# A change to a kernel

A Trainium2 kernel in Tile for eight cores. Each change is traced through the code before it is run; then its result is given, and at the end why.

## The inputs

From the reference program:

~~~python
kernel_name = 'mk_pixart_seq_d1_seqx_r4_af85eb'
~~~

The reference program's inputs, by name, type and shape, before any split over the cores:

~~~text
x: bfloat16 [4, 512, 256]
cond_1024: bfloat16 [4, 256]
ctx_1024: bfloat16 [4, 1601, 256]
L0_xcond_w_ada: bfloat16 [256, 2304]
L0_xcond_b_ada: bfloat16 [2304]
L0_xcond_w_qkv: bfloat16 [256, 768]
L0_xcond_b_qkv: bfloat16 [768]
L0_xcond_w_so: bfloat16 [256, 256]
L0_xcond_b_so: bfloat16 [256]
L0_xcond_w_q: bfloat16 [256, 256]
L0_xcond_b_q: bfloat16 [256]
L0_xcond_w_kv: bfloat16 [256, 512]
L0_xcond_b_kv: bfloat16 [512]
L0_xcond_w_co: bfloat16 [256, 256]
L0_xcond_b_co: bfloat16 [256]
L0_xcond_w_m1: bfloat16 [256, 2048]
L0_xcond_b_m1: bfloat16 [2048]
L0_xcond_w_m2: bfloat16 [1024, 256]
L0_xcond_b_m2: bfloat16 [256]
~~~

## The kernel

This version passes the check below. Parts that the changes do not touch are left out, as marked.

~~~python
from concourse import bass, mybir
from concourse.masks import make_identity
A = mybir.AluOpType
AF = mybir.ActivationFunctionType
ET = mybir.EngineType
F = mybir.dt.float32
B = mybir.dt.bfloat16
H = mybir.dt.float16
X = mybir.AxisListType.X
C = 256
HID = 1024
LC = 1601
NKT = 13
EPS = 1e-6
CSZ = [100] * 15 + [101]
SPL = [(0, 400), (400, 400), (800, 400), (1200, 401)]
MSC = 256.0
def input_shard_spec():
    bb = ("core_a", "core_b")
    return {
        "x": (bb, None, None),
        "cond_1024": (bb, None),
        "ctx_1024": (bb, None, None),
    }
def kernel(tc, ins, outs):
# ... lines 26 to 30 left out
    W = {k[len("L0_xcond_"):]: v for k, v in ins.items() if k.startswith("L0_xcond_")}
    with tc.sbuf_pool(name="const", bufs=1) as cp, \
# ... lines 33 to 36 left out
        def sbank(dt=F, n=512):
            return psS.tile([128, n if dt == F else 2 * n], dt, name="sb_", tag="S")
# ... lines 39 to 42 left out
        xt = cp.tile([128, 2, C], B, name="xt")
        condc = cp.tile([128, 2], B, name="condc")
        wada = cp.tile([128, 2, 9 * C], B, name="wada")
        wada_v = W["w_ada"][:, :].rearrange("(k p) n -> p k n", p=128)
        brow = cp.tile([96, 128], B, name="brow")
        nc.gpsimd.memset(brow[:], 0.0)
        rows = {}
        def brl(eng, key, ap, r0, n):
            eng.dma_start(out=brow[r0:r0 + n, :], in_=ap.rearrange("(r p) -> r p", p=128))
            rows[key] = r0
        def wload(name, eng, kk):
            n = W[name].shape[1]
            t = cp.tile([128, kk, n], B, name=name)
            eng.dma_start(out=t[:], in_=W[name][:, :].rearrange("(k p) n -> p k n", p=128))
            return t
        rv = lambda ap: ap.rearrange("(o n) -> o n", o=1)
        rowv = cp.tile([1, 9 * C], B, name="rowv")
# ... lines 60 to 67 left out
        ctxs = cp.tile([128, NKT, C], B, name="ctxs")
# ... lines 69 to 90 left out
        bm1r = cp.tile([128, 128], B, name="bm1r")
# ... lines 92 to 97 left out
        mhalf = cp.tile([128, 1], F, name="mhalf")
        nc.vector.memset(mhalf[:], -0.5)
        zt = cp.tile([128, 512], B, name="zt")
        nc.vector.memset(zt[:], 0.0)
        warm = cp.tile([128, 1], F, name="warm")
        nc.scalar.activation(out=warm[:], in_=mhalf[:], func=AF.Exp)
        ident = cp.tile([128, 128], B, name="ident")
        make_identity(nc, ident[:])
        wsq, wsk, wqp, wkp = [cp.tile([128, 2, 16, 32], B, name=nm) for nm in ("wsq", "wsk", "wqp", "wkp")]
        for t in (wsq, wsk, wkp, wqp):
            nc.vector.memset(t[:], 0.0)
        onesr = cp.tile([128, 128], B, name="onesr")
        nc.vector.memset(onesr[:], 1.0)
        onesb = cp.tile([8, 128], B, name="onesb")
        nc.vector.memset(onesb[:], 0.0)
        nc.vector.memset(onesb[:].rearrange("a (j e) -> a j e", e=32)[:, :, 16:19], 1.0)
        sqrow, skrow, cqrow = [cp.tile([128, 4, 128], B, name=nm) for nm in ("sqrow", "skrow", "cqrow")]
# ... lines 115 to 117 left out
        t3s = cp.tile([128, 16, 32], H, name="t3s")
        nc.vector.memset(t3s[:], 0.0)
        svs = []
        for i in range(2):
            sv = cp.tile([128, 16, 17], B, name=f"sv{i}")
            nc.vector.memset(sv[:, :, 16:17], 1.0)
            svs.append(sv)
        cqz = [cp.tile([128, 4, 4, 128], B, name=f"cqz{i}") for i in range(2)]
        kT = cp.tile([128, 4, NKT * 128], B, name="kT")
        Vc = cp.tile([128, NKT, 16, 17], B, name="Vc")
        nident = cp.tile([128, 128], B, name="nident")
        t3b = [cp.tile([128, 4, 32], B, name=f"t3_{i}") for i in range(2)]
        qz = [[cp.tile([128, 128], B, name=f"qz{j}{e}") for e in range(2)] for j in range(4)]
        nc.vector.memset(cqz[0][:], 0.0)
        nc.vector.memset(kT[:, :, LC:], 0.0)
        identh = cp.tile([128, 128], H, name="identh")
        ind = cp.tile([128, 16, 128], B, name="ind")
        nc.vector.tensor_copy(out=identh[:], in_=ident[:])
        def const_pool():
            nc.gpsimd.memset(Vc[:, :, :, 16:17], 1.0)
            nc.gpsimd.tensor_scalar(out=nident[:], in0=ident[:], scalar1=-1.0, scalar2=0.0, op0=A.mult, op1=A.add)
            nc.gpsimd.memset(cqrow[:], 0.0)
            nc.gpsimd.memset(bz[:], 0.0)
            for t in t3b:
                nc.gpsimd.memset(t[:], 0.0)
            for j in range(4):
                for t in qz[j]:
                    nc.gpsimd.memset(t[:], 0.0)
        def padw(t, src, scale, eng):
            eng.tensor_scalar(out=t[:, :, :, 0:16], in0=src.rearrange("p k (h d) -> p k h d", d=16),
                              scalar1=scale, scalar2=0.0, op0=A.mult, op1=A.add)
        bcol = cp.tile([128, 96], F, name="bcol")
        bcolb = cp.tile([128, 96], B, name="bcolb")
        ce = cp.tile([128, 2], F, name="ce")
        csil = cp.tile([128, 2], B, name="csil")
        csb = cp.tile([128, 2, 128], B, name="csb")
        mc = cp.tile([128, 18], F, name="mc")
        def bias_cols(lo, hi):
            def f():
                bT = sbank(B)
                nc.tensor.transpose(bT[:, lo:hi], brow[lo:hi, :], ident[lo:hi, lo:hi])
                nc.vector.tensor_copy(out=bcol[:, lo:hi], in_=bT[:, lo:hi])
                nc.vector.tensor_copy(out=bcolb[:, lo:hi], in_=bT[:, lo:hi])
            return f
        def dummy(n):
            po = psO.tile([128, 512], F, name="pw", tag="O")
            for _ in range(n):
                nc.tensor.matmul(po[:], lhsT=zt[:, 0:128], rhs=zt[:], start=True, stop=True)
        def bias_ones():
            oT_ = sbank(B)
            nc.tensor.transpose(oT_[:, 0:8], onesb[:], ident[0:8, 0:8])
            r = rows["ck"]
            nc.vector.tensor_tensor(out=bcol[:, r:r + 4], in0=bcol[:, r:r + 4], in1=oT_[:, 0:4], op=A.add)
        def cond_silu():
            nc.scalar.activation(out=ce[:], in_=condc[:], func=AF.Exp, scale=-1.0)
            nc.vector.tensor_scalar(out=ce[:], in0=ce[:], scalar1=1.0, scalar2=None, op0=A.add)
            nc.vector.reciprocal(out=ce[:], in_=ce[:])
            nc.vector.tensor_tensor(out=csil[:], in0=ce[:], in1=condc[:], op=A.mult)
            nc.gpsimd.tensor_copy(out=csb[:], in_=csil[:].unsqueeze(2).to_broadcast([128, 2, 128]))
        def ada_cols(lo, hi):
            pm = sbank()
            for c in range(lo, hi):
                for k in range(2):
                    nc.tensor.matmul(pm[:, c:c + 1], lhsT=wada[:, k, c * 128:(c + 1) * 128],
                                     rhs=csil[:, k:k + 1], start=(k == 0), stop=(k == 1))
            nc.vector.tensor_tensor(out=mc[:, lo:hi], in0=pm[:, lo:hi], in1=bcol[:, lo:hi], op=A.add)
            nc.vector.tensor_scalar(out=mc[:, lo + 2:hi], in0=mc[:, lo + 2:hi], scalar1=1.0, scalar2=None, op0=A.add)
        gB = cp.tile([128, 3, C], B, name="gB")
        browg = cp.tile([1, 3, C], B, name="browg")
        wsog = cp.tile([128, 2, C], B, name="wsog")
        wcog = cp.tile([128, 2, C], B, name="wcog")
        wm2g = cp.tile([128, 8, C], B, name="wm2g")
        bz = cp.tile([128, C], B, name="bz")
        def gate_stages(gi, src, t, kk, key):
            o = 3 * gi + 2
            st = {}
            def a():
                pg = sbank()
                for k in range(2):
                    nc.tensor.matmul(pg[:, 0:C], lhsT=csb[:, k, :], rhs=wada[:, k, o * C:(o + 1) * C],
                                     start=(k == 0), stop=False)
                nc.tensor.matmul(pg[:, 0:C], lhsT=onesr[0:1, :], rhs=rowv[0:1, (3 + gi) * C:(4 + gi) * C], start=False, stop=True)
                nc.scalar.copy(out=gB[:, gi, :], in_=pg[:, 0:C])
            def mul(k):
                def f():
                    nc.gpsimd.tensor_tensor(out=t[:, k:k + 2, :], in0=src[:, k:k + 2, :],
                                            in1=gB[:, gi:gi + 1, :].to_broadcast([128, 2, C]), op=A.mult)
                return f
            def b():
                nc.gpsimd.tensor_tensor(out=browg[0:1, gi, :] if gi < 2 else bz[0:1, :], in0=rowv[0:1, gi * C:(gi + 1) * C],
                                        in1=gB[0:1, gi, :], op=A.mult)
            def c():
                pr = sbank()
                for k in range(2):
                    nc.tensor.matmul(pr[0:1, 0:C], lhsT=bcolb[:, rows[key] + k:rows[key] + k + 1], rhs=t[:, k, :],
                                     start=(k == 0), stop=(k == 1))
                nc.vector.tensor_tensor(out=browg[0:1, gi, :], in0=browg[0:1, gi, :], in1=pr[0:1, 0:C], op=A.add)
            return [a] + [mul(k) for k in range(0, kk, 2)] + [b] + ([c] if key is not None else [])
        def ln_stages(src, i, ci, hT, fast=False):
            st = {}
            def a():
                s6 = wp.tile([128, 6], F, name="st")
                mv = wp.tile([128, 2], F, name="mv")
                rs = wp.tile([128, 1], F, name="rs")
                nc.vector.bn_stats(out=s6[:], in_=src[:, i, :])
                nc.vector.bn_aggr(out=mv[:], in_=s6[:])
                if fast:
                    nc.vector.tensor_scalar(out=rs[:], in0=mv[:, 1:2], scalar1=EPS, scalar2=None, op0=A.add)
                else:
                    nc.gpsimd.tensor_scalar(out=rs[:], in0=mv[:, 1:2], scalar1=EPS, scalar2=1.0, op0=A.add, op1=A.mult)
                nc.gpsimd.tensor_tensor(out=rs[:], in0=rs[:], in1=mhalf[:], op=A.pow)
                st["mv"], st["rs"] = mv, rs
            def b():
                xn = wp.tile([128, C], H, name="xn")
                nc.vector.tensor_scalar(out=xn[:], in0=src[:, i, :], scalar1=st["mv"][:, 0:1], scalar2=st["rs"][:],
                                        op0=A.subtract, op1=A.mult)
                st["xn"] = xn
            def c():
                pts = [sbank(H), sbank(H)] if i == 0 or fast else [sbank(H)] * 2
                for k in range(2):
                    nc.tensor.transpose(pts[k][:, k * 128:(k + 1) * 128], st["xn"][:, k * 128:(k + 1) * 128], identh[:])
                def post():
                    for k in range(2):
                        i_ = pts[k][:, k * 128:(k + 1) * 128]
                        if k == 0 or (i == 1 and not fast):
                            nc.scalar.activation(out=hT[:, k, :], in_=i_, func=AF.Identity,
                                                 scale=mc[:, ci + 2 + k:ci + 3 + k], bias=mc[:, ci + k:ci + k + 1])
                        else:
                            nc.vector.tensor_scalar(out=hT[:, k, :], in0=i_, scalar1=mc[:, ci + 2 + k:ci + 3 + k],
                                                    scalar2=mc[:, ci + k:ci + k + 1], op0=A.mult, op1=A.add)
                return post
            return [a, b, c]
        def out_stages(get_po, i, wg, gi, src, dst):
            st = {}
            def a():
                ri = wp.tile([128, 16], F, name="ri")
                on = wp.tile([128, 16, 16], B, name="on")
                pov = get_po()[:, 0:272].rearrange("p (h e) -> p h e", e=17)
                nc.vector.reciprocal(out=ri[:], in_=pov[:, :, 16])
                nc.vector.tensor_tensor(out=on[:], in0=pov[:, :, 0:16], in1=ri[:].unsqueeze(2).to_broadcast([128, 16, 16]),
                                        op=A.mult)
                st["on"] = on
            def b():
                onf = st["on"][:].rearrange("p h d -> p (h d)")
                pt = sbank(B)
                for k in range(2):
                    nc.tensor.transpose(pt[:, k * 128:(k + 1) * 128], onf[:, k * 128:(k + 1) * 128], ident[:])
                def post():
                    oT = wp.tile([128, 256], B, name="oT")
                    nc.scalar.copy(out=oT[:], in_=pt[:, 0:256])
                    st["oT"] = oT
                return post
            def c():
                px = sbank()
                for k in range(2):
                    nc.tensor.matmul(px[:, 0:C], lhsT=st["oT"][:, k * 128:(k + 1) * 128], rhs=wg()[:, k, :],
                                     start=(k == 0), stop=False)
                nc.tensor.matmul(px[:, 0:C], lhsT=onesr[0:1, :], rhs=browg[0:1, gi, :], start=False, stop=True)
                return lambda: nc.vector.tensor_tensor(out=dst[:, i, :], in0=px[:, 0:C], in1=src[:, i, :], op=A.add)
            return [a, b, c]
        x1 = cp.tile([128, 2, C], F, name="x1")
        x2 = cp.tile([128, 2, C], F, name="x2")
        x3 = [cp.tile([128, C], B, name=f"x3_{i}") for i in range(2)]
        hT2 = [cp.tile([128, 2, 128], H, name=f"hT2_{i}") for i in range(2)]
        def proj(wt, hT, pq, a, last=True):
            for k in range(2):
                nc.tensor.matmul(pq, lhsT=wt[:, k, 4 * a:4 * a + 4, :].rearrange("p j e -> p (j e)"), rhs=hT[:, k, :],
                                 start=(k == 0), stop=(k == 1 and last))
        def front_stages(i):
            hT1 = cp.tile([128, 2, 128], H, name=f"hT1_{i}")
            sq = cp.tile([128, 4, 128], H, name=f"sq{i}")
            sk = cp.tile([128, 4, 128], H, name=f"sk{i}")
            mx = cp.tile([128, 4, 4], F, name=f"mx{i}")
            Ps = cp.tile([128, 4, 4, 128], B, name=f"Ps{i}")
            st = {}
            L = ln_stages(xt, i, 0, hT1)
            def mk_proj(wt, row, dst, eng):
                def f():
                    pq = sbank()
                    for a in range(4):
                        proj(wt, hT1, pq[:, a * 128:(a + 1) * 128], a, last=False)
                        nc.tensor.matmul(pq[:, a * 128:(a + 1) * 128], lhsT=row[:, a, :], rhs=onesr[:], start=False, stop=True)
                    return lambda: eng(out=dst[:].rearrange("p a q -> p (a q)"), in_=pq[:])
                return f
            L.append(mk_proj(wsq, sqrow, sq, nc.scalar.copy))
            L.append(mk_proj(wsk, skrow, sk, nc.vector.tensor_copy if i == 0 else nc.scalar.copy))
            def fv():
                pv = sbank()
                for k in range(2):
                    nc.tensor.matmul(pv[:, 0:C], lhsT=hT1[:, k, :], rhs=wqkv[:, k, 2 * C:3 * C], start=(k == 0), stop=(k == 1))
                return lambda: nc.scalar.copy(out=svs[i][:, :, 0:16], in_=pv[:, 0:C].rearrange("p (h d) -> p h d", d=16))
            def mk_s(j):
                def f():
                    ps = sbank()
                    for a in range(4):
                        nc.tensor.matmul(ps[:, a * 128:(a + 1) * 128], lhsT=sq[32 * j:32 * j + 16, a, :],
                                         rhs=sk[32 * j:32 * j + 16, a, :], start=True, stop=True, tile_position=(32 * j, 0))
                    return lambda: nc.vector.tensor_reduce(out=mx[:, :, j], in_=ps[:].rearrange("p (a k) -> p a k", a=4), axis=X, op=A.max)
                return f
            L += [mk_s(0), mk_s(1), mk_s(2), mk_s(3), fv]
            sqa = cp.tile([128, 4, 128], H, name=f"sqa{i}")
            def ft():
                nc.vector.tensor_scalar(out=t3s[:, :, 16], in0=mx[:].rearrange("p a j -> p (a j)"), scalar1=-1.0 / MSC,
                                        scalar2=None, op0=A.mult)
            def fqa():
                pq2 = [sbank() for _ in range(2 - i)]
                for e in range(2):
                    for aa in range(2):
                        a = 2 * e + aa
                        off = aa * 128 + (256 * e if i == 1 else 0)
                        o_ = pq2[e if i == 0 else 0][:, off:off + 128]
                        proj(wsq, hT1, o_, a, last=False)
                        nc.tensor.matmul(o_, lhsT=sqrow[:, a, :], rhs=onesr[:], start=False, stop=False)
                        nc.tensor.matmul(o_, lhsT=t3s[:, 4 * a:4 * a + 4, :].rearrange("p j e -> p (j e)"),
                                         rhs=identh[:], start=False, stop=True)
                def post():
                    sqf = sqa[:].rearrange("p a q -> p (a q)")
                    if i == 1:
                        nc.scalar.copy(out=sqf, in_=pq2[0][:])
                    else:
                        nc.scalar.copy(out=sqf[:, 0:256], in_=pq2[0][:, 0:256])
                        nc.vector.tensor_copy(out=sqf[:, 256:512], in_=pq2[1][:, 0:256])
                return post
            def mk_st(j):
                def f():
                    ps = sbank()
                    for a in range(4):
                        nc.tensor.matmul(ps[:, a * 128:(a + 1) * 128], lhsT=sk[32 * j:32 * j + 17, a, :],
                                         rhs=sqa[32 * j:32 * j + 17, a, :], start=True, stop=True, tile_position=(32 * j, 0))
                    return lambda: nc.scalar.activation(out=Ps[:, j, :, :].rearrange("p a q -> p (a q)"), in_=ps[:], func=AF.Exp)
                return f
            L += [ft, fqa] + [mk_st(j) for j in range(4)]
            def fpv():
                po = sbank()
                for hh in range(16):
                    nc.tensor.matmul(po[:, hh * 17:hh * 17 + 17], lhsT=Ps[:, hh % 4, hh // 4, :], rhs=svs[i][:, hh, :],
                                     start=True, stop=True)
                st["po"] = po
# ... lines 356 to 358 left out
            def mk_fcq(e):
                def f():
                    pq = sbank()
                    for aa in range(2):
                        a = 2 * e + aa
                        o_ = pq[:, aa * 128:(aa + 1) * 128]
                        proj(wqp, hT2[i], o_, a, last=False)
                        nc.tensor.matmul(o_, lhsT=cqrow[:, a, :], rhs=onesr[:], start=False, stop=True)
                    def post():
                        for j in range(4):
                            o_ = cqz[i][32 * j:32 * j + 32, j, 2 * e:2 * e + 2, :].rearrange("p a q -> p (a q)")
                            (nc.scalar.copy if e == 0 or i == 1 else nc.vector.tensor_copy)(out=o_, in_=pq[32 * j:32 * j + 32, 0:256])
                    return post
                return f
            L += [mk_fcq(0), mk_fcq(1)]
            return L
        def run(f):
            p = f()
            if callable(p):
                p()
        po_x = [None, None]
        hT3s = [cp.tile([128, 2, 128], H, name=f"hT3_{i}") for i in range(2)]
        gTs = [cp.tile([128, 8, 128], B, name=f"gT{i}") for i in range(2)]
        def back_stages(i):
            hT3, gT = hT3s[i], gTs[i]
            L = out_stages(lambda: po_x[i], i, lambda: wcog, 1, x1, x2)
            L += ln_stages(x2, i, 12, hT3, i == 1)
            st = {}
            def bias(half, q4, t, o):
                g = 8 * half + 4 * q4
                nc.tensor.matmul(t[:, o:o + 512], lhsT=bm1r[:], rhs=ind[:, g:g + 4, :].rearrange("p c q -> p (c q)"), start=True,
                                 stop=False, skip_group_check=True)
            def mm(half, q4, t, o):
                for cc in range(4):
                    c = 8 * half + 4 * q4 + cc
                    for k in range(2):
                        nc.tensor.matmul(t[:, o + cc * 128:o + (cc + 1) * 128], lhsT=wm1[:, k, c * 128:(c + 1) * 128], rhs=hT3[:, k, :],
                                         start=False, stop=(k == 1), skip_group_check=True)
            def silu(q4, t, o):
                s_ = wp.tile([128, 512], B, name="sl_", bufs=4)
                st["s%d" % q4] = s_
                nc.scalar.activation(out=s_[:], in_=t[:, o:o + 512], func=AF.Silu)
            def mul(q4, t, o):
                nc.vector.tensor_tensor(out=gT[:, 4 * q4:4 * q4 + 4, :].rearrange("p c n -> p (c n)"), in0=st["s%d" % q4][:],
                                        in1=t[:, o:o + 512], op=A.mult)
            def mlp2(e, pz):
                if e == 0:
                    nc.tensor.matmul(pz[:, 0:C], lhsT=ind[:, 0, :], rhs=bz[:], start=True, stop=False)
                for c in range(4 * e, 4 * e + 4):
                    nc.tensor.matmul(pz[:, 0:C], lhsT=gT[:, c, :], rhs=wm2g[:, c, :], start=False, stop=(c == 7))
            def fin(pz):
                nc.vector.tensor_tensor(out=x3[i][:], in0=pz[:, 0:C], in1=x2[:, i, :], op=A.add)
            return L, dict(bias=bias, mm=mm, silu=silu, mul=mul, mlp2=mlp2, fin=fin)
        ctxT = cp.tile([128, 2, NKT * 128], B, name="ctxT")
        def ctx_t(g, eng):
            def f():
                pt = psY.tile([128, 2048], B, name="pt", tag="Y")
                pv = pt[:, 0:1024].rearrange("p (t k n) -> p t k n", t=4, k=2)
                tn = 4 if g < 3 else 1
                n = 128 if g < 3 else 65
                for t in range(tn):
                    for k in range(2):
                        nc.tensor.transpose(pv[:, t, k, 0:n], ctxs[0:n, 4 * g + t, k * 128:(k + 1) * 128], ident[0:n, 0:n])
                for k in range(2):
                    o_ = ctxT[:, k, 512 * g:512 * g + tn * 128].rearrange("p (t n) -> p t n", n=128)
                    eng(out=o_[:, :, 0:n], in_=pv[:, 0:tn, k, 0:n])
            return f
        def k_piece(a, chunks, big, dve=False):
            def f():
                r = rows["ck"] + a
                pk = psY.tile([128, 1024], F, name="pk", tag="Y") if big else sbank()
# ... lines 430 to 435 left out
                if dve:
                    nc.vector.tensor_scalar(out=kT[:, a, s0:s0 + n], in0=pk[:, 0:n], scalar1=bcol[:, r:r + 1], scalar2=None, op0=A.add)
                else:
                    nc.scalar.activation(out=kT[:, a, s0:s0 + n], in_=pk[:, 0:n], func=AF.Identity, bias=bcol[:, r:r + 1])
            return f
        KCH = [(0, 512), (512, 512), (1024, 512), (1536, 65)]
        def v_piece(t, big, eng):
            def f():
                pv = psY.tile([128, 1024], F, name="pv", tag="Y") if big else sbank()
                tn = 2 if t < 12 else 1
                n = 128 if t < 12 else 65
                for e in range(tn):
                    for k in range(2):
                        nc.tensor.matmul(pv[0:n, e * C:(e + 1) * C], lhsT=ctxT[:, k, (t + e) * 128:(t + e) * 128 + n],
                                         rhs=wkv[:, k, C:2 * C], start=(k == 0), stop=(k == 1))
                eng(out=Vc[0:n, t:t + tn, :, 0:16], in_=pv[0:n, 0:tn * C].rearrange("p (t h d) -> p t h d", t=tn, d=16))
            return f
        vcp, acp = nc.vector.tensor_copy, nc.scalar.copy
        units = [(i, hh) for i in range(2) for hh in range(16)]
        nu = len(units)
        full = [cp.tile([128, 16, 16], B, name=f"full{i}") for i in range(2)]
        m12 = [cp.tile([128, 16, 16], F, name=f"m12_{i}") for i in range(2)]
        ust = [{} for _ in units]
        def a_start(n):
            ust[n]["cand"] = wp.tile([128, 128], F, name="cand", bufs=3)
            ust[n]["S"] = [None] * 4
        def a_mm(n, k):
            i, hh = units[n]
            s0, sn = SPL[k]
            ps = sbank()
            ust[n]["S"][k] = ps
            nc.tensor.matmul(ps[:, 0:sn], lhsT=cqz[i][:, hh % 4, hh // 4, :], rhs=kT[:, hh // 4, s0:s0 + sn], start=True, stop=True)
        def a_max(n, k, e0):
            ps = ust[n]["S"][k]
            o = CSZ[4 * k] * e0
            for e in range(e0, e0 + 2):
                gi = 4 * k + e
                nc.vector.max(out=ust[n]["cand"][:, gi * 8:gi * 8 + 8], in_=ps[:, o:o + CSZ[gi]])
                o += CSZ[gi]
        def a_tail(n, k):
# ... lines 476 to 480 left out
            elif k == 1:
                s["cand2"] = wp.tile([128, 128], F, name="cand2", bufs=3)
                nc.vector.match_replace(out=s["cand2"][:], in_to_replace=m[:, hh, 0:8], in_values=s["cand"][:], imm_value=-3.0e38)
            elif k == 2:
                nc.vector.max(out=m[:, hh, 8:16], in_=s["cand2"][:])
                th = wp.tile([128, 4], F, name="th", bufs=3)
                t3 = t3b[n % 2][:, hh % 4, :]
                g = nc.gpsimd if n < nu - 1 else nc.vector
                t = m[:, hh, 15:16]
                g.tensor_scalar(out=th[:, 0:1], in0=m[:, hh, 0:1], scalar1=1e-6, scalar2=0.0, op0=A.mult, op1=A.add)
                g.tensor_scalar(out=th[:, 1:2], in0=t, scalar1=-2e-6, scalar2=th[:, 0:1], op0=A.mult, op1=A.add)
                g.tensor_scalar(out=th[:, 2:3], in0=th[:, 1:2], scalar1=th[:, 0:1], scalar2=t, op0=A.max, op1=A.subtract)
                g.tensor_copy(out=t3[:, 16:17], in_=th[:, 2:3])
# ... lines 494 to 497 left out
                g.tensor_scalar(out=full[i][:, hh, :], in0=s["cand"][:].rearrange("p (c e) -> p c e", e=8)[:, :, 7], scalar1=t,
                                scalar2=0.0, op0=A.is_ge, op1=A.add)
        zc = [cp.tile([128, 16], F, name=f"zc{i}") for i in range(2)]
        tz = [cp.tile([128, 16], F, name=f"tz{i}") for i in range(2)]
        okc = [cp.tile([128, 1], B, name=f"okc{i}") for i in range(2)]
        flag = cp.tile([1, 1], mybir.dt.int32, name="flag")
        def z_cand(i):
            st = {}
            def a():
                d_ = wp.tile([128, 16, 16], F, name="zd")
                st["d"] = d_
                nc.gpsimd.tensor_tensor(out=d_[:], in0=m12[i][:], in1=m12[i][:, :, 15:16].to_broadcast([128, 16, 16]), op=A.subtract)
            def b():
                nc.scalar.activation(out=st["d"][:], in_=st["d"][:], func=AF.Exp)
            def c():
                nc.vector.tensor_reduce(out=zc[i][:], in_=st["d"][:], axis=X, op=A.add)
                fl = wp.tile([128, 16], F, name="fl")
                nc.vector.tensor_reduce(out=fl[:], in_=full[i][:], axis=X, op=A.max)
                nc.gpsimd.tensor_scalar(out=fl[:], in0=fl[:], scalar1=-0.6, scalar2=0.6, op0=A.mult, op1=A.add)
                nc.gpsimd.tensor_scalar(out=tz[i][:], in0=zc[i][:], scalar1=0.004, scalar2=0.0, op0=A.mult, op1=A.add)
                nc.gpsimd.tensor_tensor(out=tz[i][:], in0=tz[i][:], in1=fl[:], op=A.add)
                nc.gpsimd.tensor_tensor(out=zc[i][:], in0=zc[i][:], in1=fl[:], op=A.add)
            return [a, b, c]
        def z_check(i):
            pov = po_x[i][:, 0:272].rearrange("p (h e) -> p h e", e=17)
            dz = wp.tile([128, 16], F, name="dz")
            nc.vector.tensor_tensor(out=dz[:], in0=pov[:, :, 16], in1=zc[i][:], op=A.subtract)
            nc.vector.scalar_tensor_tensor(out=dz[:], in0=dz[:], scalar=-1.0, in1=dz[:], op0=A.mult, op1=A.max)
            nc.vector.tensor_tensor(out=dz[:], in0=dz[:], in1=tz[i][:], op=A.is_le)
            with nc.allow_low_precision(reason="counts up to 16 are exact"):
                nc.vector.tensor_reduce(out=okc[i][:], in_=dz[:], axis=X, op=A.add)
        def make_qa(n):
            i, hh = units[n]
            a, j = hh // 4, hh % 4
            pa = sbank()
            nc.tensor.matmul(pa[:, 0:128], lhsT=ident[:], rhs=cqz[i][:, j, a, :], start=True, stop=False)
            nc.tensor.matmul(pa[:, 0:128], lhsT=t3b[n % 2][:].rearrange("p j e -> p (j e)"), rhs=ident[:], start=False, stop=True)
            ust[n]["pa"] = pa
        def evac_qa(n):
            i, hh = units[n]
            a, j = hh // 4, hh % 4
            nc.scalar.copy(out=qz[j][a % 2][32 * j:32 * j + 32, :], in_=ust[n]["pa"][32 * j:32 * j + 32, 0:128])
        HALF = [(0, 7), (7, 6)]
        def b_st(n, e, dve):
            i, hh = units[n]
            a, j = hh // 4, hh % 4
            t0, tn = HALF[e]
            py = psY.tile([128, 1024], F, name="py", tag="Y")
            ust[n]["py%d" % e] = py
            for t in range(tn):
                nc.tensor.matmul(py[:, t * 128:(t + 1) * 128], lhsT=kT[:, a, (t0 + t) * 128:(t0 + t + 1) * 128],
                                 rhs=qz[j][a % 2][:], start=(t % 4 == 0), stop=dve, skip_group_check=True)
        def b_w(n, e, dve):
            nn = HALF[e][1] * 128
            Wt = wp.tile([128, 1024], B, name="Wt", bufs=4)
            ust[n]["w%d" % e] = Wt
            py = ust[n]["py%d" % e]
            if dve:
                nc.scalar.activation(out=Wt[:, 0:nn], in_=py[:, 0:nn], func=AF.Exp)
            else:
                nc.scalar.activation(out=Wt[:, 0:nn], in_=py[:, 0:nn], func=AF.Relu, scale=-1.0e6)
        def b_add(n, e):
            nn = HALF[e][1] * 128
            py = ust[n]["py%d" % e]
            for c0 in range(0, nn, 512):
                cn = min(512, nn - c0)
                nc.tensor.matmul(py[:, c0:c0 + cn], lhsT=nident[:], rhs=ust[n]["w%d" % e][:, c0:c0 + cn], start=False, stop=True,
                                 skip_group_check=True)
        def b_e(n, e, dve):
            t0, tn = HALF[e]
            nn = tn * 128
            py = ust[n]["py%d" % e]
            if e == 0:
                ust[n]["P"] = wp.tile([128, NKT * 128], B, name="P", bufs=3)
            P = ust[n]["P"][:, t0 * 128:t0 * 128 + nn]
            if dve:
                nc.vector.scalar_tensor_tensor(out=P, in0=py[:, 0:nn], scalar=0.0, in1=ust[n]["w%d" % e][:, 0:nn],
                                               op0=A.is_ge, op1=A.mult)
            else:
                nc.scalar.activation(out=P, in_=py[:, 0:nn], func=AF.Exp)
        def b_pv(n, lo, hi):
            i, hh = units[n]
            if hh == 0 and lo == 0:
                po_x[i] = psO.tile([128, 512], F, name="po", tag="O")
            po = po_x[i]
            for t in range(lo, hi):
                m = 128 if t < 12 else 65
                nc.tensor.matmul(po[:, hh * 17:hh * 17 + 17], lhsT=ust[n]["P"][0:m, t * 128:(t + 1) * 128],
                                 rhs=Vc[0:m, t, hh, :], start=(t == 0), stop=(t == NKT - 1))
        if True:
# ... lines 588 to 601 left out
            def pads():
                nc.gpsimd.tensor_scalar(out=padv(cqrow)[:, :, 0:16], in0=rowv[0:1, 6 * C:7 * C].rearrange("o (h d) -> o h d", d=16),
                                        scalar1=0.25, scalar2=0.0, op0=A.mult, op1=A.add)
                padw(wqp, wq[:], 0.25, nc.gpsimd)
                nc.gpsimd.memset(cqz[1][:], 0.0)
# ... lines 607 to 609 left out
            def pe(k):
                def f():
                    held[k] = F1[k]()
                return f
            def po(k):
                return lambda: held.pop(k)()
            pro = {
                2: [d(4), F1[0]], 3: [bias_cols(32, 38)], 4: [d(3)], 5: [], 6: [], 7: [ctx_t(0, acp)],
# ... lines 618 to 625 left out
            for k, f in enumerate(F0):
                if k < 2:
                    continue
                run(f)
                for g in pro.get(k, []):
                    g()
            kp = [k_piece(a, c, True) for a in (1, 2, 3) for c in (KCH[0:2], KCH[2:4])]
            fill = kp[0:2] + [v_piece(t, True, acp) for t in (8, 10, 12)] + kp[2:]
            front = F1[8:] + [bias_cols(64, 66)] + gate_stages(1, wco, wcog, 2, "cv") + [lambda: ada_cols(12, 16)]
            front += gate_stages(2, wm2, wm2g, 8, None)
            post = None
            LAG = 3
            tick = 0
            a_start(0)
            a_mm(0, 0)
            for n in range(nu):
# ... lines 642 to 645 left out
                for k in range(4):
                    if k == 1 and 0 <= n - 2 < nu:
                        make_qa(n - 2)
                    if hasv:
# ... lines 650 to 652 left out
                        elif k == 1:
                            b_add(v, 0)
                            b_w(v, 1, False)
                        elif k == 2:
                            b_add(v, 1)
                            b_e(v, 0, False)
                    if k == 1 and 0 <= n - 2 < nu:
# ... lines 660 to 673 left out
                    if n < nu:
                        if k < 3:
                            a_mm(n, k + 1)
                        elif n + 1 < nu:
                            a_start(n + 1)
                            a_mm(n + 1, 0)
                    tl = (n - 1) if k == 0 and 0 <= n - 1 < nu else None
                    if tl is not None:
                        a_tail(tl, 0)
                    if n < nu:
                        a_max(n, k, 0)
                    if tl is not None:
                        a_tail(tl, 1)
                    if n < nu:
                        a_max(n, k, 2)
                    if tl is not None:
                        a_tail(tl, 2)
                    if post is not None:
                        post()
                        post = None
                    if n == 17 and k == 1:
                        front[0:0] = z_cand(0)
                    if n == 14 and k == 1:
                        front[0:0] = [lambda: nc.gpsimd.tensor_copy(out=ind[:], in_=ident[:, 0:16].unsqueeze(2).to_broadcast([128, 16, 128]))]
                    if fill:
                        fill.pop(0)()
                    if front and (k in (2, 3) or n < 2):
                        post = front.pop(0)()
                        post = post if callable(post) else None
                    tick += 1
            assert not fill and not front
            L_ = nu - 1
            P3 = [(0, 4), (4, 4), (8, 4), (12, 1)]
            last = {}
            def l_st(e):
                i, hh = units[L_]
                a, j = hh // 4, hh % 4
                py = sbank()
                last[e] = py
                for t in range(P3[e][1]):
                    nc.tensor.matmul(py[:, t * 128:(t + 1) * 128], lhsT=kT[:, a, (P3[e][0] + t) * 128:(P3[e][0] + t + 1) * 128],
                                     rhs=qz[j][a % 2][:], start=(t == 0), stop=True, skip_group_check=True)
            def l_x(e):
                Wt = wp.tile([128, 512], B, name="Wl", bufs=4)
                last["w", e] = Wt
                nn = P3[e][1] * 128
                nc.scalar.activation(out=Wt[:, 0:nn], in_=last[e][:, 0:nn], func=AF.Exp)
            def l_m(e):
                if e == 0:
                    ust[L_]["P"] = wp.tile([128, NKT * 128], B, name="P", bufs=3)
                nn = P3[e][1] * 128
                nc.vector.scalar_tensor_tensor(out=ust[L_]["P"][:, P3[e][0] * 128:P3[e][0] * 128 + nn], in0=last[e][:, 0:nn], scalar=0.0,
                                               in1=last["w", e][:, 0:nn], op0=A.is_ge, op1=A.mult)
            def tail_mlp(m, ga):
                u = [sbank(), sbank()]
                for q in range(2):
                    m["bias"](0, q, u[q], 0)
                for q in range(2):
                    m["mm"](0, q, u[q], 0)
                    m["silu"](q, u[q], 0)
                gb = psY.tile([128, 1024], F, name="pm", tag="Y")
                m["bias"](1, 1, gb, 0)
                m["mm"](1, 0, ga, 0)
                m["mm"](1, 1, gb, 0)
                return u, gb
            def warmup(t, n):
                for _ in range(n):
                    nc.tensor.matmul(t[:, 0:512], lhsT=zt[:, 0:128], rhs=zt[:], start=True, stop=True, skip_group_check=True)
            zc1 = z_cand(1)
            a_tail(L_, 0)
            b_st(L_ - 2, 1, True)
            b_w(L_ - 2, 0, False)
            a_tail(L_, 1)
            make_qa(L_ - 1)
            b_add(L_ - 2, 0)
            a_tail(L_, 2)
            if post is not None:
                post()
            zc1[0]()
            b_w(L_ - 2, 1, True)
            b_pv(L_ - 3, 0, NKT)
            evac_qa(L_ - 1)
            b_e(L_ - 2, 0, False)
            b_st(L_ - 1, 0, True)
            make_qa(L_)
            b_e(L_ - 2, 1, True)
            zc1[1]()
            b_w(L_ - 1, 0, True)
            b_st(L_ - 1, 1, True)
            evac_qa(L_)
            b_w(L_ - 1, 1, False)
            zc1[2]()
            b_e(L_ - 1, 0, True)
            b_add(L_ - 1, 1)
            for e in range(3):
                l_st(e)
            b_pv(L_ - 2, 0, NKT)
            for e in range(3):
                l_x(e)
            m0 = mlp0
            u0 = psY.tile([128, 1024], F, name="pm", tag="Y")
            warmup(u0, 1)
            for q in range(2):
                m0["bias"](0, q, u0, 512 * q)
            l_m(0)
            l_st(3)
            l_x(3)
            b_e(L_ - 1, 1, False)
            l_m(1)
            l_m(2)
            l_m(3)
            for q in range(2):
                m0["mm"](0, q, u0, 512 * q)
            b_pv(L_ - 1, 0, NKT)
            b_pv(L_, 0, NKT)
            m0["silu"](0, u0, 0)
            g0 = psY.tile([128, 1024], F, name="pm", tag="Y")
            for q in range(2):
                m0["bias"](1, q, g0, 512 * q)
            m0["mm"](1, 0, g0, 0)
            bs1, m1 = back_stages(1)
            run(bs1[0])
            z_check(1)
            run(bs1[1])
            m0["silu"](1, u0, 512)
            pf = sbank()
            for i in range(2):
                nc.tensor.matmul(pf[0:1, 0:1], lhsT=okc[i][:], rhs=onesr[:, 0:1], start=(i == 0), stop=(i == 1))
            x_ = bs1[2]()
            m0["mul"](0, g0, 0)
            x_()
            nc.vector.tensor_scalar(out=flag[:], in0=pf[0:1, 0:1], scalar1=4095.5, scalar2=None, op0=A.is_lt)
            run(bs1[3])
            m0["mm"](1, 1, g0, 512)
            m0["mul"](1, g0, 512)
            pz0 = psO.tile([128, 512], F, name="pz", tag="O")
            ga = psY.tile([128, 1024], F, name="pm", tag="Y")
            warmup(ga, 2)
            m0["mlp2"](0, pz0)
            m1["bias"](1, 0, ga, 0)
            run(bs1[4])
            x_ = bs1[5]()
            m0["mlp2"](1, pz0)
            x_()
            m0["fin"](pz0)
            u1, gb = tail_mlp(m1, ga)
            m1["mul"](0, ga, 0)
            m1["mul"](1, gb, 0)
            pz1 = sbank()
            m1["mlp2"](0, pz1)
        region.__exit__(None, None, None)
        bad = nc.values_load(flag[0:1, 0:1], min_val=0, max_val=1)
        with tc.If(bad == 0, preferred_fallthrough_block=True) as cmp:
            with tc.manual_schedule(engines={ET.PE, ET.Activation, ET.DVE, ET.Pool}):
                m1["mlp2"](1, pz1)
                m1["fin"](pz1)
        with cmp.Else():
            Ss = cp.tile([128, LC], F, name="Ss")
            R1 = cp.tile([128, LC], F, name="R1")
            for i in range(2):
                for hh in range(16):
                    n = 16 * i + hh
                    for e in range(2):
                        py = psY.tile([128, 1024], F, name="py", tag="Y")
                        for s0, sn in ((0, 512), (512, 512 if e == 0 else 65)):
                            o = 1024 * e + s0
                            nc.tensor.matmul(py[:, s0:s0 + sn], lhsT=cqz[i][:, hh % 4, hh // 4, :], rhs=kT[:, hh // 4, o:o + sn],
                                             start=True, stop=True)
                        m = 1024 if e == 0 else LC - 1024
                        nc.scalar.copy(out=Ss[:, 1024 * e:1024 * e + m], in_=py[:, 0:m])
                    mm8 = wp.tile([128, 16], F, name="mm8")
                    nm = wp.tile([128, 1], F, name="nm")
# ... lines 846 to 848 left out
                    nc.vector.match_replace(out=R1[:], in_to_replace=mm8[:, 8:16], in_values=R1[:], imm_value=-3.0e38)
                    nc.vector.tensor_scalar(out=nm[:], in0=mm8[:, 0:1], scalar1=-1.0, scalar2=None, op0=A.mult)
                    nc.scalar.activation(out=Ss[:], in_=Ss[:], func=AF.Exp, bias=nm[:])
                    Pq = wp.tile([128, NKT * 128], B, name="P", bufs=3)
                    nc.vector.scalar_tensor_tensor(out=Pq[:, 0:LC], in0=R1[:], scalar=-2.9e38, in1=Ss[:], op0=A.is_lt, op1=A.mult)
                    P = wp.tile([128, NKT * 128], B, name="P", bufs=3)
                    ust[n]["P"] = P
                    for t0 in range(0, NKT, 7):
                        pt = psY.tile([128, 2048], B, name="pt", tag="Y")
                        for t in range(t0, min(t0 + 7, NKT)):
                            mt = 128 if t < 12 else 65
                            nc.tensor.transpose(pt[0:mt, (t - t0) * 128:(t - t0 + 1) * 128], Pq[:, t * 128:t * 128 + mt], ident[:])
                        for t in range(t0, min(t0 + 7, NKT)):
                            mt = 128 if t < 12 else 65
                            nc.scalar.copy(out=P[0:mt, t * 128:(t + 1) * 128], in_=pt[0:mt, (t - t0) * 128:(t - t0 + 1) * 128])
                    b_pv(n, 0, NKT)
                bs, ml = back_stages(i)
                for f in bs:
                    run(f)
                ga = psY.tile([128, 1024], F, name="pm", tag="Y")
                ml["bias"](1, 0, ga, 0)
                u1, gb = tail_mlp(ml, ga)
                ml["mul"](0, ga, 0)
                ml["mul"](1, gb, 0)
                pz = sbank()
                for e in range(2):
                    ml["mlp2"](e, pz)
                ml["fin"](pz)
        every = [cp.tile([128, 8, C], B, name=f"every{i}") for i in range(2)]
        ov = out[:, :, :].rearrange("b (t p) c -> p (b t) c", p=128)
        with tc.collective(replica_groups=[list(range(8))], shared_outs=[every[0][:], every[1][:]], sems=2) as cc:
            r0, r1 = cc.sems
            cc.remote_dma_broadcast_einops(every[0][:], x3[0][:], remote_sem=r0, repeat="R p f -> S p R f")
            cc.remote_dma_broadcast_einops(every[1][:], x3[1][:], remote_sem=r1, repeat="R p f -> S p R f")
            cc.wait_inc(r0, 16, acquire=[every[0][:]])
            nc.sync.dma_start(out=ov[64:128, 0:16:2, :], in_=every[0][64:128])
            nc.scalar.dma_start(out=ov[0:64, 1:16:2, :], in_=every[0][0:64])
            cc.wait_inc(r1, 16, acquire=[every[1][:]])
        nc.sync.dma_start(out=ov[64:128, 1:16:2, :], in_=every[1][64:128])
        nc.scalar.dma_start(out=ov[0:64, 2:16:4, :], in_=every[1][0:64, 0:8:2, :])
        nc.sync.dma_start(out=ov[0:64, 0:16:4, :], in_=every[1][0:64, 1:8:2, :])
~~~

## The check

Each version is built for the chip and then run in the instruction-level simulator with its race detector on. The run must end, and the outputs must be finite and agree with the reference within bounds. A version can fail by a data race, a semaphore race, a deadlock, NaN or inf, wrong values, a read of memory that it has not written, or a refusal by the build. The simulator fills memory that was never written with NaN and refuses most reads of bytes that still belong to an earlier tile. Tile gives a tile its slot at its first write; tiles of one tag take their slots in the order in which the code first writes them, while other ready work may be reordered; a deadlock over slots is found when the kernel is built.

## Change 1, to the kernel above

~~~diff
--- before.py
+++ after.py
@@ -233,7 +233,7 @@
                                         op0=A.subtract, op1=A.mult)
                 st["xn"] = xn
             def c():
-                pts = [sbank(H), sbank(H)] if i == 0 or fast else [sbank(H)] * 2
+                pts = [sbank(H), sbank(H)] if i == 0 else [sbank(H)] * 2
                 for k in range(2):
                     nc.tensor.transpose(pts[k][:, k * 128:(k + 1) * 128], st["xn"][:, k * 128:(k + 1) * 128], identh[:])
                 def post():
@@ -389,9 +389,9 @@
                 nc.tensor.matmul(t[:, o:o + 512], lhsT=bm1r[:], rhs=ind[:, g:g + 4, :].rearrange("p c q -> p (c q)"), start=True,
                                  stop=False, skip_group_check=True)
             def mm(half, q4, t, o):
-                for cc in range(4):
-                    c = 8 * half + 4 * q4 + cc
-                    for k in range(2):
+                for k in range(2):
+                    for cc in range(4):
+                        c = 8 * half + 4 * q4 + cc
                         nc.tensor.matmul(t[:, o + cc * 128:o + (cc + 1) * 128], lhsT=wm1[:, k, c * 128:(c + 1) * 128], rhs=hT3[:, k, :],
                                          start=False, stop=(k == 1), skip_group_check=True)
             def silu(q4, t, o):
@@ -406,8 +406,8 @@
                     nc.tensor.matmul(pz[:, 0:C], lhsT=ind[:, 0, :], rhs=bz[:], start=True, stop=False)
                 for c in range(4 * e, 4 * e + 4):
                     nc.tensor.matmul(pz[:, 0:C], lhsT=gT[:, c, :], rhs=wm2g[:, c, :], start=False, stop=(c == 7))
-            def fin(pz):
-                nc.vector.tensor_tensor(out=x3[i][:], in0=pz[:, 0:C], in1=x2[:, i, :], op=A.add)
+            def fin(pz, dst=None):
+                nc.vector.tensor_tensor(out=(dst or x3[i])[:], in0=pz[:, 0:C], in1=x2[:, i, :], op=A.add)
             return L, dict(bias=bias, mm=mm, silu=silu, mul=mul, mlp2=mlp2, fin=fin)
         ctxT = cp.tile([128, 2, NKT * 128], B, name="ctxT")
         def ctx_t(g, eng):
@@ -724,18 +724,6 @@
                 nn = P3[e][1] * 128
                 nc.vector.scalar_tensor_tensor(out=ust[L_]["P"][:, P3[e][0] * 128:P3[e][0] * 128 + nn], in0=last[e][:, 0:nn], scalar=0.0,
                                                in1=last["w", e][:, 0:nn], op0=A.is_ge, op1=A.mult)
-            def tail_mlp(m, ga):
-                u = [sbank(), sbank()]
-                for q in range(2):
-                    m["bias"](0, q, u[q], 0)
-                for q in range(2):
-                    m["mm"](0, q, u[q], 0)
-                    m["silu"](q, u[q], 0)
-                gb = psY.tile([128, 1024], F, name="pm", tag="Y")
-                m["bias"](1, 1, gb, 0)
-                m["mm"](1, 0, ga, 0)
-                m["mm"](1, 1, gb, 0)
-                return u, gb
             def warmup(t, n):
                 for _ in range(n):
                     nc.tensor.matmul(t[:, 0:512], lhsT=zt[:, 0:128], rhs=zt[:], start=True, stop=True, skip_group_check=True)
@@ -764,9 +752,9 @@
             b_w(L_ - 1, 1, False)
             zc1[2]()
             b_e(L_ - 1, 0, True)
-            b_add(L_ - 1, 1)
             for e in range(3):
                 l_st(e)
+            b_add(L_ - 1, 1)
             b_pv(L_ - 2, 0, NKT)
             for e in range(3):
                 l_x(e)
@@ -807,16 +795,24 @@
             m0["mm"](1, 1, g0, 512)
             m0["mul"](1, g0, 512)
             pz0 = psO.tile([128, 512], F, name="pz", tag="O")
+            m0["mlp2"](0, pz0)
+            u1 = [sbank(), sbank()]
+            for q in range(2):
+                m1["bias"](0, q, u1[q], 0)
             ga = psY.tile([128, 1024], F, name="pm", tag="Y")
-            warmup(ga, 2)
-            m0["mlp2"](0, pz0)
             m1["bias"](1, 0, ga, 0)
+            m0["mlp2"](1, pz0)
             run(bs1[4])
-            x_ = bs1[5]()
-            m0["mlp2"](1, pz0)
-            x_()
+            run(bs1[5])
             m0["fin"](pz0)
-            u1, gb = tail_mlp(m1, ga)
+            m1["mm"](0, 0, u1[0], 0)
+            m1["silu"](0, u1[0], 0)
+            m1["mm"](1, 0, ga, 0)
+            m1["mm"](0, 1, u1[1], 0)
+            m1["silu"](1, u1[1], 0)
+            gb = psY.tile([128, 1024], F, name="pm", tag="Y")
+            m1["bias"](1, 1, gb, 0)
+            m1["mm"](1, 1, gb, 0)
             m1["mul"](0, ga, 0)
             m1["mul"](1, gb, 0)
             pz1 = sbank()
@@ -865,15 +861,22 @@
                 bs, ml = back_stages(i)
                 for f in bs:
                     run(f)
-                ga = psY.tile([128, 1024], F, name="pm", tag="Y")
-                ml["bias"](1, 0, ga, 0)
-                u1, gb = tail_mlp(ml, ga)
-                ml["mul"](0, ga, 0)
-                ml["mul"](1, gb, 0)
+                u = psY.tile([128, 1024], F, name="pm", tag="Y")
+                for q in range(2):
+                    ml["bias"](0, q, u, 512 * q)
+                    ml["mm"](0, q, u, 512 * q)
+                    ml["silu"](q, u, 512 * q)
+                u = psY.tile([128, 1024], F, name="pm", tag="Y")
+                for q in range(2):
+                    ml["bias"](1, q, u, 512 * q)
+                    ml["mm"](1, q, u, 512 * q)
+                    ml["mul"](q, u, 512 * q)
                 pz = sbank()
                 for e in range(2):
                     ml["mlp2"](e, pz)
-                ml["fin"](pz)
+                x3f = wp.tile([128, C], B, name="x3f")
+                ml["fin"](pz, x3f)
+                nc.gpsimd.tensor_copy(out=x3[i][:], in_=x3f[:])
         every = [cp.tile([128, 8, C], B, name=f"every{i}") for i in range(2)]
         ov = out[:, :, :].rearrange("b (t p) c -> p (b t) c", p=128)
         with tc.collective(replica_groups=[list(range(8))], shared_outs=[every[0][:], every[1][:]], sems=2) as cc:
~~~

### Trace

1. Hunks in the diff's order.
 - `ln_stages.c`: `pts` becomes one S bank used twice for every `i == 1`, the `fast` case included.
 - `mm`: the `k` loop goes outside the `cc` loop; same columns of `t`, same `wm1`, same `hT3`.
 - `fin`: optional destination `dst`.
 - `tail_mlp`: removed.
 - `b_add(L_ - 1, 1)`: moves behind the three `l_st` calls (PE order; tags Y and S).
 - Straight tail: `warmup(ga, 2)` goes; two S tiles `u1` get their biases before `bs1[4]` and `bs1[5]`; `m0["mlp2"](1, pz0)` moves earlier; `tail_mlp` is written out in a new order.
 - `Else`: the first-half MLP moves from S banks to one Y tile, the second half to another; new wp tile `x3f`, copied to `x3[i]` by Pool.

2. Shared `pts`. For `back_stages(1)`, `fast` is True and `i` is 1, so both transposes go to one tile: k=0 at columns 0–127, k=1 at 128–255 of an H tile of 1024 columns, 2 KiB, one bank. Does the second transpose hurt the first? The Trainium skill's PSUM page says a 2-byte transpose clears the bank's bits, not its data, and writes aligned words; each run is 128 elements, even, at byte 0 or 256. Both blocks stand.

3. Who reads it? `if k == 0 or (i == 1 and not fast)` gives k=0 to ScalarE, while k=1 with `fast` goes to `nc.vector.tensor_scalar`. Two engines now read one bank. The skill's PSUM page says reads against reads of one bank × quadrant collide. Do they run at the same time? Both go through the same tile, and Tile serialises any same-bank pair of two engines within a tensor, so a wait is placed between the ACTIVATE and the `tensor_scalar`. The cost is time only. The destinations `hT[:, 0, :]` and `hT[:, 1, :]` are disjoint.

4. `mm` reordered. `bias` does `start=True` over `t[:, o:o + 512]`, 2048 bytes, one bank, all 128 partitions, setting the bits of all 512 columns. First trips now: k=0 with cc=0,1,2,3, all `start=False`, adding to set bits; then k=1 with cc=0..3. No `first_mm` falls between. Middle trip (half 0, q4 1, k=0, cc=2): c=6, columns `o+256:o+384`. Last trip of half 1, q4 1: c=15, columns `o+384:o+512`. Each column block receives bias, k=0, k=1 in that order, so the sum is unchanged. `stop` sits only on k=1 and `skip_group_check=True` remains.

5. `fin`. `(dst or x3[i])[:]`: with no argument `dst` is None and `x3[i]` is taken; the two straight calls `m0["fin"](pz0)` and `m1["fin"](pz1)` are as before. With `x3f` the expression tests a tile object for truth; nothing printed shows a tile being false. One PSUM input `pz` and one SBUF input `x2`: legal on VectorE.

6. `b_add(L_ - 1, 1)` behind `l_st(0..2)`. It needs `b_w(L_ - 1, 1, False)`, still earlier, and the py1 tile, still live. Can the three `l_st` block PE in front of it in a ring? If an `l_st` lacks a slot, it waits for an earlier S tile: `pa` of `make_qa(L_)`, released by `evac_qa(L_)` earlier in code, or at worst the tile of `l_st(0)`, released by `l_m(0)`. `l_m(0)` needs `l_x(0)`; on ACT ahead of it stand `b_w(L_ - 1, 1, False)` and older work, on DVE `b_e(L_ - 1, 0, True)` and `zc1[2]`. None needs this `b_add`; its reader `b_e(L_ - 1, 1, False)` comes after. No ring.

7. S slots in the straight tail. In code order: `pt` (`bs1[1]`), `pf`, `px` (`bs1[2]`), then `u1[0]`, `u1[1]`, then `pts`, then `pz1`. `pt` is read by `oT`; `px` by `x_()`; `pf` by the `flag` op; all three reads are in code before `u1`. So `u1` can be written. `pts` then comes while both `u1` tiles are held: their last readers are the `silu` calls, which need `mm`, which needs `hT3`, which needs `pts`. Three S slots are therefore needed at once; with two this would be a ring.

8. How many S slots are there? The pool lines (33–36) are left out. Bound: a Y tile of `[128, 1024]` F is two banks. In the drain `b_st(L_ - 2, 1, True)` is written before `b_add(L_ - 2, 0)` on PE, with py0 still live, so Y has at least two slots, 4 banks. Three Y slots would leave two banks for S and O together. With Y at 2, S and O share four banks. S at 3 with O at 1 fits, and so does S at 2 with O at 2; the printed code does not force either. The main loop holds S[k], S[k+1], a pending `post` tile and `pa` nearly together, which favours three. With `pts` in one bank the demand is exactly 3. Deadlock stays possible, on an unseen number.

9. After `pts`: `pz1` is the next S tile and takes a slot freed by `pts` or `u1[0]`; their readers (`run(bs1[5])`, `silu(0)`) precede it and do not need `pz1`.

10. Y slots: `u0`, `g0`, `ga`, `gb`. `ga` reuses `u0`'s slot, whose readers `silu(0)` and `silu(1)` on `u0` are earlier. `gb` reuses `g0`'s, read by `m0["mul"](0, ...)` and `(1, ...)`, earlier. `ga` is held until `m1["mul"](0, ga, 0)`, which comes after `bias`/`mm` of `gb` on PE; those wait only for `g0`. No ring. Without `warmup(ga, 2)`, the first write of `ga` is `bias(1, 0)` with `start=True` over its first bank; only columns 0–511 of `ga` and `gb` are used or read. Nothing unwritten is read.

11. `m0["mlp2"]`: (0) opens `pz0` with `start=True` on `bz`; (1) closes it with c=4..7, reading `gT` from `m0["mul"](1, g0, 512)`, earlier in code. The `start=True` biases in between go to other tiles, hence other banks. `pz0` in O waits for `po_x[1]`, read by `bs1[0]` and `z_check(1)`, earlier. `m1["bias"]` needs `bm1r` and `ind`, both already used by `m0`.

12. Readers in the new order: `silu(0, u1[0])` after `mm(0, 0)`, `silu(1, u1[1])` after `mm(0, 1)`, `mul(0, ga)` after `mm(1, 0)`, `mul(1, gb)` after `mm(1, 1)`. The keys `s0` and `s1` are set before the multiplications. `sl_` has 4 buffers.

13. `Else`. First `u`: q=0 at 0–511, q=1 at 512–1023, one bank each, so each `start=True` bias clears only its own bank. `silu` fills s0 and s1. The second `u` is a fresh tile: `mul(0)` and `mul(1)` read offsets 0 and 512 after their `mm`. No name of the removed `tail_mlp` remains. S demand falls.

14. `x3f`: 512 bytes per partition per wp buffer, small. VectorE writes all 256 columns, Pool reads SBUF and writes SBUF `x3[i]`, same bf16: legal, and Tile orders both the RAW on `x3f` and the WAW against `m0["fin"]`. The broadcasts read `x3` after the branch.

15. Weighing: the arithmetic, group flags, readers and operands all close. The riskiest new access is the `pts` transpose while `u1` holds two S slots; with the single-bank `pts = ... [sbank(H)] * 2` the demand is three, which fits eight banks beside Y's four. The shared-bank read by ScalarE and VectorE is ordered by Tile. The forecast is a pass, with a slot deadlock as the remaining risk if S has only two slots.

Verdict before the run: it passes the check (chance of passing: 80 in 100).

### Result

The version passed the check.

## Why change 1 passed

A near version deadlocked:

~~~text
concourse.bass_interp.DeadlockException: Deadlock detected!
Tile py_3659 (needed by I-3656, BassTileConditionalBlock from kernel.py::811) is waiting for a slot of tag 'Y' of pool 'psY' (bufs=2); only 1 of that tag's slots is held (by pm_3627), but this control-flow block can't start until as many are free as its body uses.
If the tiles on a line above must be live at the same time, raise bufs= for their tag or give some of them another tag.
Core 0, ins I-5698, InstRemoteDMABroadcastHostgenTriggerAnt from kernel.py::884 deadlocked waiting for instruction I-4703, InstTensorTensor from kernel.py::410 to complete in instruction I-5698
[cut]
~~~

From that version to this one (the hunks that bear on the fault; one other is left out):

~~~diff
--- before.py
+++ after.py
@@ -806,8 +806,23 @@
             run(bs1[5])
             m0["fin"](pz0)
+            m1["mm"](0, 0, u1[0], 0)
+            m1["silu"](0, u1[0], 0)
+            m1["mm"](1, 0, ga, 0)
+            m1["mm"](0, 1, u1[1], 0)
+            m1["silu"](1, u1[1], 0)
+            gb = psY.tile([128, 1024], F, name="pm", tag="Y")
+            m1["bias"](1, 1, gb, 0)
+            m1["mm"](1, 1, gb, 0)
+            m1["mul"](0, ga, 0)
+            m1["mul"](1, gb, 0)
+            pz1 = sbank()
+            m1["mlp2"](0, pz1)
         region.__exit__(None, None, None)
-        tc.mark_branch_hint_location("exact")
         bad = nc.values_load(flag[0:1, 0:1], min_val=0, max_val=1)
-        with tc.If(bad != 0, preferred_fallthrough_block=True, label="exact"):
+        with tc.If(bad == 0, preferred_fallthrough_block=True) as cmp:
+            with tc.manual_schedule(engines={ET.PE, ET.Activation, ET.DVE, ET.Pool}):
+                m1["mlp2"](1, pz1)
+                m1["fin"](pz1)
+        with cmp.Else():
             Ss = cp.tile([128, LC], F, name="Ss")
             R1 = cp.tile([128, LC], F, name="R1")
@@ -847,35 +862,20 @@
                 for f in bs:
                     run(f)
-                if i == 0:
-                    u = psY.tile([128, 1024], F, name="pm", tag="Y")
-                    for q in range(2):
-                        ml["bias"](0, q, u, 512 * q)
-                        ml["mm"](0, q, u, 512 * q)
-                        ml["silu"](q, u, 512 * q)
-                    u = psY.tile([128, 1024], F, name="pm", tag="Y")
-                    for q in range(2):
-                        ml["bias"](1, q, u, 512 * q)
-                        ml["mm"](1, q, u, 512 * q)
-                        ml["mul"](q, u, 512 * q)
-                    pz = sbank()
-                    for e in range(2):
-                        ml["mlp2"](e, pz)
-                    ml["fin"](pz)
-        def tail_mlp():
-            with tc.manual_schedule(engines={ET.PE, ET.Activation, ET.DVE}):
-                m1["mm"](0, 0, u1[0], 0)
-                m1["silu"](0, u1[0], 0)
-                m1["mm"](1, 0, ga, 0)
-                m1["mm"](0, 1, u1[1], 0)
-                m1["silu"](1, u1[1], 0)
-                gb = psY.tile([128, 1024], F, name="pm", tag="Y")
-                m1["bias"](1, 1, gb, 0)
-                m1["mm"](1, 1, gb, 0)
-                m1["mul"](0, ga, 0)
-                m1["mul"](1, gb, 0)
-                pz1 = sbank()
-                m1["mlp2"](0, pz1)
-                m1["mlp2"](1, pz1)
-                m1["fin"](pz1)
+                u = psY.tile([128, 1024], F, name="pm", tag="Y")
+                for q in range(2):
+                    ml["bias"](0, q, u, 512 * q)
+                    ml["mm"](0, q, u, 512 * q)
+                    ml["silu"](q, u, 512 * q)
+                u = psY.tile([128, 1024], F, name="pm", tag="Y")
+                for q in range(2):
+                    ml["bias"](1, q, u, 512 * q)
+                    ml["mm"](1, q, u, 512 * q)
+                    ml["mul"](q, u, 512 * q)
+                pz = sbank()
+                for e in range(2):
+                    ml["mlp2"](e, pz)
+                x3f = wp.tile([128, C], B, name="x3f")
+                ml["fin"](pz, x3f)
+                nc.gpsimd.tensor_copy(out=x3[i][:], in_=x3f[:])
         every = [cp.tile([128, 8, C], B, name=f"every{i}") for i in range(2)]
         ov = out[:, :, :].rearrange("b (t p) c -> p (b t) c", p=128)
@@ -883,5 +883,4 @@
             r0, r1 = cc.sems
             cc.remote_dma_broadcast_einops(every[0][:], x3[0][:], remote_sem=r0, repeat="R p f -> S p R f")
-            tail_mlp()
             cc.remote_dma_broadcast_einops(every[1][:], x3[1][:], remote_sem=r1, repeat="R p f -> S p R f")
             cc.wait_inc(r0, 16, acquire=[every[0][:]])
~~~

The place that could most easily break is the start of the conditional block. By the message, a control-flow block cannot start until as many slots of a tag are free as its body uses, and `psY` has `bufs=2`.

In the near version one Y slot was still held by `pm_3627`. By the printed lines this is `ga`, the one tile named `pm` that is written before the block and read after it. Its bias was written before the `If`, but `m1["mul"](0, ga, 0)` stood in `tail_mlp()`, called after the block between the two broadcasts. The exact arm begins with `py_3659`, needed both slots and could not start. The reads that would free `ga` come behind it. The broadcast's wait for the `fin` add, I-4703, is a further consequence.

Here `m1["mul"](0, ga, 0)` and `m1["mul"](1, gb, 0)` stand before `region.__exit__`, so both Y slots come free without the block. Of the PSUM tiles only `pz1`, an S tile, is carried into the `If`, where `m1["fin"](pz1)` ends it. The pass shows that enough S slots remained for the `Else`.

The second risk, `pts` written while both `u1` tiles are held, needs three S slots with `[sbank(H)] * 2`.

On a chip. No chip run of this version is shown, and a pass in the simulator leaves that open.

The trace in hindsight. Step 15 decided it: S demand of three beside Y's four banks. It reached the pass without the rule the near run turns on, that a conditional block waits for free slots. Step 10 does release `ga` and `gb`, but asks only about a ring among the MLP tiles; `pz1` held across the `If` was not examined.

Step 10 is false in "those wait only for `g0`": `m1["mm"](1, 1, gb, 0)` also needs `hT3`. The conclusion stands, since `bs1[5]` is earlier.

Step 8 rested on left-out pool lines. The near message gives Y two slots. The pass then excludes S at 2, by step 7's own ring; with eight banks, likely S is 3 and O is 1.

To carry over. When PSUM work is moved across a Tile conditional, count for each tag the tiles written before it, not used in it and read after it, and check that the slots left cover those that the block's body uses.
